# A change to a kernel

A Trainium2 kernel in Tile. Each change is traced through the code before it is run; then its result is given, and at the end why.

## The inputs

From the reference program:

~~~python
kernel_name = 'mk_cond_resid_d4_seqx_r4_e2dbf8'
~~~

The reference program's inputs, by name, type and shape:

~~~text
x: float32 [64, 64, 512]
itok_B_1_198: int32 [64]
itok_Bx257_0_4111: int32 [64, 257]
itok_B_37_3939: int32 [64]
itok_B_0_15: int32 [64]
itok_B_0_6: int32 [64]
L0_cond_weights: float32 [200, 64, 64]
L1_cond_Wq: float32 [512, 512]
L1_cond_Wk: float32 [256, 512]
L1_cond_Wv: float32 [256, 512]
L1_cond_Wo: float32 [512, 512]
L1_cond_q_norm_scale: float32 [64]
L1_cond_k_norm_scale: float32 [64]
L1_cond_k_blocks: float32 [4112, 4, 16, 64]
L1_cond_v_blocks: float32 [4112, 4, 16, 64]
L2_cond_W: float32 [16, 512, 512]
L2_cond_b: float32 [16, 512]
L3_cond_W: float32 [512, 512]
L3_cond_A: float32 [8, 16, 512]
L3_cond_Bm: float32 [8, 512, 16]
L3_cond_scalings: float32 [8]
~~~

## The kernel

This version passes the check below.

~~~python
from collections import deque
from contextlib import ExitStack, nullcontext
import numpy as np
import concourse.bass as bass
import concourse.tile as tile
from concourse import mybir
from concourse.masks import make_identity
from concourse._compat import with_exitstack
F32 = mybir.dt.float32
F16 = mybir.dt.float16
I32 = mybir.dt.int32
AF = mybir.ActivationFunctionType
ALU = mybir.AluOpType
AX = mybir.AxisListType
PSUM = bass.MemoryType.PSUM
DRAM = bass.MemoryType.DRAM
NB, T, D = 64, 64, 512
NPAIR = NB // 2
G, HD, BLOCK, NBLK = 4, 64, 16, 257
NKB = 4112
NW = 21
WIN = NW * BLOCK
NT3 = 3
TS = WIN // NT3
MOFF = 270
TWO_PI = 6.283185307179586
PI_LO = 3.1415925
C1 = 6.28125
C2 = float(np.float32(np.frombuffer(np.uint32(np.frombuffer(np.float32(TWO_PI - C1).tobytes(), np.uint32)[0] & 0xFFFFF000).tobytes(), np.float32)[0]))
C3 = float(TWO_PI - C1 - C2)
MAGIC = 12582912.0
WS = 64.0
def bc(ap, n, axis):
    a = ap.unsqueeze(axis)
    shape = list(a.shape)
    shape[axis] = n
    return a.to_broadcast(shape)
@with_exitstack
def body(ctx, tc, x, kvc, wq, wkv, wo, w3, at, bt, w2, b2, l0w, btwin, irow, icol, frow, fcol,
         c_lat, c_mask, out):
    nc = tc.nc
    V, S, P, PE = nc.vector, nc.scalar, nc.gpsimd, nc.tensor
    def pool(name, bufs, **kw):
        return ctx.enter_context(tc.tile_pool(name=name, bufs=bufs, **kw))
    const = pool("const", 1)
    dram = pool("dram", 1, space=DRAM)
    ps = {n: pool("ps_" + n, k, space=PSUM) for n, k in (("m", 3), ("q", 1), ("s", 1), ("p", 2), ("o", 1))}
    kvp = pool("kvp", 3)
    nr = pool("nr", 2)
    a2 = pool("a2", 2)
    vbuf = [const.tile([TS, 2, NT3, G, HD + 1], F16, name=f"v{j}") for j in range(3)]
    for t in vbuf:
        P.memset(t[:, 0, :, :, HD:], 1.0)
        P.memset(t[:, 1, :, :, HD:], 0.0)
    x1d = dram.tile([NPAIR * 128, 1024], F16, name="x1d")
    kvnew = dram.tile([NB * T, D], F32, name="kvnew")
    wblb = dram.tile([128, 3], F32, name="wblb")
    blkb = dram.tile([NB, NW], F32, name="blkb")
    ident = const.tile([128, 128], F32, name="ident")
    make_identity(nc, ident)
    cosT = const.tile([128, NPAIR, 32], F32, name="cosT")
    sinT = const.tile([128, NPAIR, 32], F32, name="sinT")
    base_i = const.tile([TS, NT3, NB], I32, name="base_i")
    over_i = const.tile([TS, NB, NT3], I32, name="over_i")
    moff = const.tile([1, NB], I32, name="moff")
    sel = const.tile([128, NB], F32, name="sel")
    biasT = const.tile([128, 4, NB], F32, name="biasT")
    ints = const.tile([128, 4, NB], I32, name="ints")
    cond, eids, kvl, aid = (ints[:, i, :] for i in range(4))
    qs_b = const.tile([128, 3, 32], F32, name="qs_b")
    ks_b = const.tile([128, 3, 32], F32, name="ks_b")
    w_q = const.tile([128, 2, 4, 512], F16, name="w_q")
    w_o = const.tile([128, 2, 4, 512], F16, name="w_o")
    w_3 = const.tile([128, 2, 4, 512], F16, name="w_3")
    a_t = const.tile([128, 2, 4, 128], F16, name="a_t")
    b_t = const.tile([128, 2, 512], F16, name="b_t")
    def split(dst_h, dst_l, src):
        S.copy(dst_h, src)
        V.tensor_tensor(dst_l, src, dst_h, ALU.subtract)
    def mm3(pst, lhs, rhs, n, start=True, stop=True):
        seq = [(c, a, b) for c in range(n) for a, b in ((0, 0), (0, 1), (1, 0))]
        for i, (c, a, b) in enumerate(seq):
            PE.matmul(pst, lhsT=lhs(a, c), rhs=rhs(b, c), start=start and i == 0,
                      stop=stop and i == len(seq) - 1)
    def rope_tabs(sc, pr, pl):
        ta = pl.tile([128, 2, 32], F32, name="ta", tag="ta")
        tb = pl.tile([128, 2, 32], F32, name="tb", tag="tb")
        P.tensor_tensor(tb[:, 0, :], sinT[:, pr], sc[:, 2, :], ALU.mult)
        P.tensor_tensor(tb[:, 1, :], sinT[:, pr], sc[:, 0, :], ALU.mult)
        P.tensor_tensor(ta, bc(cosT[:, pr], 2, 1), sc[:, 0:2, :], ALU.mult)
        return ta, tb
    def norm_rope(dst, src, nh, tabs, pl):
        d3 = dst.rearrange("p (h d) -> p h d", h=nh)
        s4 = src.rearrange("p (h a d) -> p h a d", h=nh, a=2)
        d4 = dst.rearrange("p (h a d) -> p h a d", h=nh, a=2)
        ta, tb = tabs
        sq = pl.tile([128, nh, 64], F32, name="sq", tag="sq")
        S.activation(sq.rearrange("p h d -> p (h d)"), src, AF.Square)
        rot = pl.tile([128, nh, 2, 32], F32, name="rot", tag="rot")
        P.tensor_tensor(rot, s4[:, :, ::-1, :], bc(tb, nh, 1), ALU.mult)
        st = pl.tile([128, 3, nh], F32, name="st", tag="st")
        ss, ri, t2 = st[:, 0], st[:, 1], st[:, 2]
        yield
        V.tensor_reduce(ss, sq, AX.X, ALU.add)
        V.tensor_scalar(ss, ss, 64.0e-6, None, ALU.add)
        S.activation(ri, ss, AF.Ln)
        S.activation(ri, ri, AF.Exp, scale=-0.5)
        yield
        V.tensor_tensor(d4, s4, bc(ta, nh, 1), ALU.mult)
        V.scalar_tensor_tensor(t2, ri, -0.5, ri, ALU.mult, ALU.mult)
        yield
        V.tensor_tensor(t2, t2, ss, ALU.mult)
        V.tensor_tensor(d4, d4, rot, ALU.add)
        yield
        V.scalar_tensor_tensor(ri, t2, 1.5, ri, ALU.add, ALU.mult)
        yield
        V.tensor_tensor(d3, d3, bc(ri, 64, 2), ALU.mult)
    dyn, kvs = [], {}
    def dyn_load(t, src, idx, hi):
        with (tc.issue_after(dyn[-1].ins) if dyn else nullcontext()):
            v = nc.sync.value_load(idx, min_val=0, max_val=hi)
        dyn.append(nc.sync.dma_start(out=t, in_=src(v)))
    def load_base(b):
        kv = kvs[b] = kvp.tile([TS, NT3, 512], F32, name="kv", tag="kv")
        for t in range(NT3):
            P.indirect_dma_start(out=kv[:, t, :], out_offset=None, in_=kvc,
                                 in_offset=bass.IndirectOffsetOnAxis(ap=base_i[:, t, b:b + 1], axis=0))
    def load_over(b):
        for t in range(NT3):
            P.indirect_dma_start(out=kvs[b][:, t, :], out_offset=None, in_=kvnew,
                                 in_offset=bass.IndirectOffsetOnAxis(ap=over_i[:, b, t:t + 1], axis=0),
                                 bounds_check=NB * T - 1, oob_is_err=False)
    with tc.tile_pool(name="wkv", bufs=1) as wkvp, tc.tile_pool(name="p1", bufs=3) as p1, \
            tc.tile_pool(name="pro", bufs=1) as pro, tc.tile_pool(name="prw", bufs=1) as prw, \
            tc.tile_pool(name="stg", bufs=1) as stg:
        w_kv = wkvp.tile([128, 2, 4, 512], F16, name="w_kv")
        def iota(t, pattern, base, cm):
            P.iota(t, pattern=pattern, base=base, channel_multiplier=cm, allow_small_or_imprecise_dtypes=True)
        def weight(dst, src, nm, diag=False):
            for c in range(0, 4, 2):
                n = src.shape[-1]
                t = stg.tile([128, 2, n], F32, name=nm, tag="wstage")
                nc.sync.dma_start(out=t, in_=src[:, c:c + 2, :])
                yield
                if diag:
                    for k in range(2):
                        sl = t[:, k, (c + k) * 128:(c + k + 1) * 128]
                        P.tensor_tensor(sl, sl, ident, ALU.add)
                S.activation(dst[:, 0, c:c + 2], t, AF.Copy, scale=WS)
                V.scalar_tensor_tensor(dst[:, 1, c:c + 2], t, WS, dst[:, 0, c:c + 2], ALU.mult, ALU.subtract)
                yield
        gens, kvns, xts, x1s, w0s = {}, {}, {}, {}, {}
        wz = [pro.tile([128, 128], F32, name=f"wz{j}") for j in range(3)]
        for t in wz:
            P.memset(t, 0.0)
        tcol = pro.tile([128, 1], F32, name="tcol")
        for j in range(2):
            iota(tcol[j * 64:(j + 1) * 64, :], [[0, 1]], 0, 1)
        hpi = pro.tile([128, 1], F32, name="hpi")
        P.memset(hpi, TWO_PI / 4)
        def ph_load(pr):
            xt = xts[pr] = p1.tile([128, D], F32, name="xt", tag="xt", bufs=5)
            nc.sync.dma_start(out=xt, in_=x[pr * 128:(pr + 1) * 128, :])
            w0 = w0s[pr] = p1.tile([128, 64], F32, name="w0", tag="w0", bufs=5)
            P.indirect_dma_start(out=w0, out_offset=None, in_=l0w,
                                 in_offset=bass.IndirectOffsetOnAxis(ap=l0i[:, pr:pr + 1], axis=0))
        nc.sync.dma_start(out=ints.rearrange("p i b -> p (i b)"), in_=irow.to_broadcast([128, 4 * NB]))
        frt = pro.tile([128, 160], F32, name="frt")
        nc.scalar.dma_start(out=frt, in_=frow.to_broadcast([128, 160]))
        def by_half(dst, src, op, operand):
            for j in range(2):
                sl = slice(j * 64, (j + 1) * 64)
                op(dst[sl, :], src[sl, :].rearrange("p (a two) -> p a two", two=2)[:, :, j], operand[sl, :])
        l0f = pro.tile([128, NPAIR], F32, name="l0f")
        by_half(l0f, cond, lambda d, i, t: V.tensor_scalar(d, i, 64.0, t, ALU.mult, ALU.add), tcol)
        l0i = pro.tile([128, NPAIR], I32, name="l0i")
        V.tensor_copy(l0i, l0f)
        ph_load(0)
        wk = weight(w_kv, wkv.rearrange("(c p) n -> p c n", p=128), "t_kv")
        next(wk)
        ph_load(1)
        fc = pro.tile([128, 53], F32, name="fc")
        nc.scalar.dma_start(out=fc, in_=fcol)
        ict = pro.tile([128, 4], I32, name="ict")
        nc.scalar.dma_start(out=ict, in_=icol)
        posf = pro.tile([128, NPAIR], F32, name="posf")
        by_half(posf, kvl, lambda d, i, t: V.tensor_scalar(d, i, t, None, ALU.add), tcol)
        ang = prw.tile([128, NPAIR, 32], F32, name="ang", tag="z")
        V.tensor_tensor(ang, bc(posf, 32, 2), bc(frt[:, 128:160], NPAIR, 1), ALU.mult)
        trn = prw.tile([128, NPAIR, 32], F32, name="trn", tag="gm")
        V.tensor_scalar(trn, ang, 1.0 / TWO_PI, MAGIC, ALU.mult, ALU.add)
        V.tensor_scalar(trn, trn, MAGIC, None, ALU.subtract)
        for cst in (C1, C2, C3):
            V.scalar_tensor_tensor(ang, trn, -cst, ang, ALU.mult, ALU.add)
        V.tensor_scalar(ang, ang, PI_LO, -PI_LO, ALU.min, ALU.max)
        S.activation(sinT, ang, AF.Sin)
        S.activation(trn, ang, AF.Abs)
        sin2 = S.activation(cosT, trn, AF.Sin, scale=-1.0, bias=hpi)
        with tc.issue_after(sin2.ins):
            S.preload_act_table_set("natural_log_exp_and_others")
        for i, t in enumerate((qs_b, ks_b)):
            V.tensor_scalar(t[:, 0:2, :].rearrange("p a d -> p (a d)"), frt[:, i * 64:(i + 1) * 64], 1.0, 8.0,
                            ALU.add, ALU.mult)
            V.tensor_scalar(t[:, 2, :], t[:, 1, :], -1.0, None, ALU.mult)
        def side():
            def window(src_i, n, nm):
                sbi = pro.tile([128, n], I32, name="sbi" + nm)
                pf = pro.tile([128, n], F32, name="pf" + nm)
                V.tensor_copy(pf, src_i)
                V.tensor_scalar(sbi, pf, -255.0, 0.0, ALU.add, ALU.max)
                V.tensor_scalar(sbi, sbi, 4, None, ALU.arith_shift_right)
                sbf = pro.tile([128, n], F32, name="sbf" + nm)
                V.tensor_copy(sbf, sbi)
                return pf, sbf
            pfb, sbb = window(kvl, NB, "b")
            delta = pro.tile([1, NB], F32, name="delta")
            V.scalar_tensor_tensor(delta, sbb[0:1, :], -16.0, pfb[0:1, :], ALU.mult, ALU.add)
            V.tensor_scalar(moff, delta, -1.0, float(MOFF), ALU.mult, ALU.add)
            yield
            kv2_i = ict[:, 2:3]
            b257, i2c, bcol, cw = fc[:, 0:1], fc[:, 1:2], fc[:, 2:3], fc[:, 3:51]
            pf2, sb2 = window(kv2_i, 1, "p")
            gi = pro.tile([128, 2], I32, name="gi")
            V.tensor_tensor(gi[:, 0:1], sb2, b257, ALU.add)
            slot_i = pro.tile([128, 1], I32, name="slot_i")
            V.tensor_scalar(slot_i, kv2_i, 4, None, ALU.arith_shift_right)
            slot_f = pro.tile([128, 1], F32, name="slot_f")
            V.tensor_copy(slot_f, slot_i)
            rof = pro.tile([128, 1], F32, name="rof")
            V.scalar_tensor_tensor(rof, slot_f, -16.0, pf2, ALU.mult, ALU.add)
            V.tensor_tensor(slot_f, slot_f, i2c, ALU.add)
            V.tensor_tensor(gi[:, 1:2], slot_f, b257, ALU.add)
            blk_i = pro.tile([NB, NW], I32, name="blk_i")
            wrb_i = pro.tile([128, NW], I32, name="wrb_i")
            P.indirect_dma_start(out=blk_i, out_offset=None, in_=btwin,
                                 in_offset=bass.IndirectOffsetOnAxis(ap=gi[0:NB, 0:1], axis=0))
            P.indirect_dma_start(out=wrb_i, out_offset=None, in_=btwin,
                                 in_offset=bass.IndirectOffsetOnAxis(ap=gi[:, 1:2], axis=0))
            yield
            yield
            blkf = pro.tile([NB, NW], F32, name="blkf")
            V.tensor_copy(blkf, blk_i)
            rowid = pro.tile([NB, NW, BLOCK], F32, name="rowid")
            offr = pro.tile([NB, BLOCK], F32, name="offr")
            iota(offr, [[1, BLOCK]], 0, 0)
            V.scalar_tensor_tensor(rowid, bc(blkf, BLOCK, 2), 16.0, bc(offr, NW, 1), ALU.mult, ALU.add)
            bps = ps["o"].tile([TS, NT3, NB], F32, name="bps", tag="o")
            for t in range(NT3):
                PE.transpose(bps[:, t, :], rowid[:, t * 7:(t + 1) * 7, :].rearrange("b j o -> b (j o)"),
                             ident[:NB, :NB])
            V.tensor_copy(base_i, bps)
            yield
            wbl = pro.tile([128, 3], F32, name="wbl")
            V.tensor_copy(wbl, wrb_i[:, 0:5:2])
            nc.scalar.dma_start(out=wblb, in_=wbl)
            nc.scalar.dma_start(out=blkb, in_=blkf)
            code = pro.tile([128, 3, BLOCK], F32, name="code")
            codef = code.rearrange("p i o -> p (i o)")
            tloc = pro.tile([128, 48], F32, name="tloc")
            V.tensor_scalar(tloc, cw, rof, None, ALU.subtract)
            ok = pro.tile([128, 3, BLOCK], F32, name="ok")
            okf = ok.rearrange("p i o -> p (i o)")
            V.tensor_scalar(okf, tloc, 0.0, None, ALU.is_ge)
            V.scalar_tensor_tensor(okf, tloc, 63.0, okf, ALU.is_le, ALU.mult)
            V.scalar_tensor_tensor(codef, tloc, bcol, okf, ALU.add, ALU.mult)
            yield
            wrow = pro.tile([128, 384], F32, name="wrow")
            nc.scalar.dma_start(out=wrow, in_=wblb.rearrange("a b -> (a b)").unsqueeze(0).to_broadcast([128, 384]))
            blkr = pro.tile([128, NB * NT3, 7], F32, name="blkr")
            nc.scalar.dma_start(out=blkr.rearrange("p a b -> p (a b)"),
                                in_=blkb.rearrange("a b -> (a b)").unsqueeze(0).to_broadcast([128, NB * NW]))
            over = pro.tile([128, 3, 128, 3], F32, name="over")
            nc.scalar.dma_start(out=over, in_=c_lat)
            yield
            for it in range(3):
                ov = over[:, it].rearrange("p a b -> p (a b)")
                V.scalar_tensor_tensor(ov, wrow, wbl[:, it:it + 1], ov, ALU.is_equal, ALU.mult)
                yield
            cps = ps["o"].tile([128, 3, BLOCK], F32, name="cps", tag="o")
            for it in range(3):
                for k in range(3):
                    PE.matmul(cps[:, it, :], lhsT=over[:, k, :, it], rhs=ok[:, k, :], start=(k == 0), stop=(k == 2))
            V.scalar_tensor_tensor(codef, cps.rearrange("p i o -> p (i o)"), 0.0, codef, ALU.is_equal, ALU.mult)
            yield
            vps = ps["o"].tile([TS, NB * NT3], F32, name="vps", tag="o")
            for it in range(3):
                z = prw.tile([128, 8, 128], F32, name="z", tag="z")
                P.memset(z, 0.0)
                V.tensor_copy(z[:, 0:7, 0:BLOCK], bc(code[:, it, :], 7, 1))
                gm = prw.tile([128, NB * NT3, 7], F32, name="gm", tag="gm")
                V.tensor_scalar(gm, blkr, wbl[:, it:it + 1], None, ALU.is_equal)
                zf = z.rearrange("p a b -> p (a b)")
                for j in range(7):
                    PE.matmul(vps, lhsT=zf[:, j * TS:(j + 1) * TS], rhs=gm[:, :, j],
                              start=(it == 0 and j == 0), stop=(it == 2 and j == 6))
                yield
            none = pro.tile([TS, NB * NT3], F32, name="none")
            V.tensor_scalar(none, vps, 0.0, 1.0e6, ALU.is_equal, ALU.mult)
            V.scalar_tensor_tensor(over_i.rearrange("p a b -> p (a b)"), vps, -1.0, none, ALU.add, ALU.add)
            yield
            bg = pro.tile([NB, D], F32, name="bg")
            P.indirect_dma_start(out=bg, out_offset=None, in_=b2,
                                 in_offset=bass.IndirectOffsetOnAxis(ap=ict[0:NB, 1:2], axis=0))
            adf = pro.tile([128, NB], F32, name="adf")
            V.tensor_copy(adf, aid)
            V.tensor_scalar(fc[:, 52:53], fc[:, 52:53], 1.0 / WS, None, ALU.mult)
            V.tensor_scalar(sel, adf, fc[:, 51:52], fc[:, 52:53], ALU.is_equal, ALU.mult)
            yield
            bgp = ps["o"].tile([128, 4, NB], F32, name="bgp", tag="o")
            for c in range(4):
                PE.transpose(bgp[:, c, :], bg[:, c * 128:(c + 1) * 128], ident[:NB, :NB])
            yield
            V.tensor_copy(biasT, bgp)
            yield from weight(w_q, wq.rearrange("(c p) n -> p c n", p=128), "t_q")
            for b in range(3):
                load_base(b)
                yield
            yield from weight(w_o, wo.rearrange("(c p) n -> p c n", p=128), "t_o")
            yield from weight(w_3, w3.rearrange("(c p) n -> p c n", p=128), "t_3", diag=True)
            yield from weight(a_t, at.rearrange("(c p) n -> p c n", p=128), "t_a")
            yield from weight(b_t.rearrange("p h (c n) -> p h c n", c=4), bt.rearrange("p (c n) -> p c n", c=4), "t_b")
        sd = side()
        def ph_wb(pr):
            for j in range(2):
                sl = slice(j * 64, (j + 1) * 64)
                P.tensor_tensor(wz[pr % 3][sl, sl], w0s[pr][sl, :], ident[sl, sl], ALU.add)
            w0s.pop(pr)
        def ph_x(pr):
            xt, wb = xts.pop(pr), wz[pr % 3]
            xps = ps["s"].tile([128, 4, 128], F32, name="xps", tag="s")
            for c in range(4):
                PE.matmul(xps[:, c, :], lhsT=xt[:, c * 128:(c + 1) * 128], rhs=wb, start=True, stop=True)
            x1 = x1s[pr] = p1.tile([128, 2, 4, 128], F16, name="x1", tag="x1")
            split(x1[:, 0], x1[:, 1], xps)
            nc.sync.dma_start(out=x1d[pr * 128:(pr + 1) * 128, :], in_=x1.rearrange("p h c t -> p (h c t)"))
        def ph_kv(pr):
            kps = ps["m"].tile([128, 512], F32, name="kps", tag="m")
            x1 = x1s.pop(pr)
            mm3(kps, lambda h, c: x1[:, h, c, :], lambda h, c: w_kv[:, h, c, :], 4)
            raw = p1.tile([128, 256], F32, name="raw", tag="raw")
            S.activation(raw, kps[:, 0:256], AF.Copy, scale=1.0 / WS)
            kvn = kvns[pr] = p1.tile([128, 512], F32, name="kvn", tag="kvn", bufs=4)
            S.activation(kvn[:, 256:512], kps[:, 256:512], AF.Copy, scale=1.0 / WS)
            gens[pr] = norm_rope(kvn[:, 0:256], raw, 4, rope_tabs(ks_b, pr, p1), p1)
            next(gens[pr])
        def ph_out(pr):
            for _ in gens.pop(pr):
                pass
            nc.sync.dma_start(out=kvnew[pr * 128:(pr + 1) * 128, :], in_=kvns.pop(pr))
        next(wk)
        ph_load(2)
        next(wk)
        ph_wb(0)
        ph_load(3)
        ph_x(0)
        next(wk)
        ph_wb(1)
        for i in range(0, NPAIR + 2):
            if i + 4 < NPAIR:
                ph_load(i + 4)
            if i + 1 < NPAIR:
                ph_x(i + 1)
            if i + 2 < NPAIR:
                ph_wb(i + 2)
            if i < NPAIR:
                ph_kv(i)
            if 0 <= i - 1 < NPAIR:
                next(gens[i - 1])
            next(sd, None)
            if 0 <= i - 2 < NPAIR:
                ph_out(i - 2)
            next(sd, None)
        for _ in sd:
            pass
    w2p = pool("w2p", 4)
    a3 = pool("a3", 2)
    def load_w2(b):
        w = w2s[b] = w2p.tile([128, 4, 512], F32, name="w2t", tag="w2t")
        dyn_load(w, lambda v: w2[bass.ds(v, 1)].rearrange("e p c n -> p (e c) n"), eids[0:1, b:b + 1], 15)
    def load_mask(b):
        m = masks[b] = a2.tile([128, WIN], F32, name="madd", tag="madd")
        dyn_load(m, lambda v: c_mask[:, bass.ds(v, WIN)], moff[0:1, b:b + 1], MOFF)
    def load_x1(pr):
        xs[pr] = a2.tile([128, 2, 4, 128], F16, name="xs", tag="xs", bufs=4)
        nc.sync.dma_start(out=xs[pr].rearrange("p h c t -> p (h c t)"), in_=x1d[pr * 128:(pr + 1) * 128, :])
    pend = deque()
    def flush(n):
        for _ in range(n):
            pend.popleft()()
    def split_later(dst_h, dst_l, src):
        S.copy(dst_h, src)
        pend.append(lambda: V.tensor_tensor(dst_l, src, dst_h, ALU.subtract))
    def q_steps(pr):
        qT = qTs[pr] = a2.tile([128, 2, 2, 2, 2, 64], F16, name="qT", tag="qT", bufs=3)
        x1 = xs[pr]
        tabs = rope_tabs(qs_b, pr, nr)
        qps = ps["q"].tile([128, 512], F32, name="qps", tag="q")
        for c in range(4):
            mm3(qps, lambda h, _: x1[:, h, c, :], lambda h, _: w_q[:, h, c, :], 1, start=c == 0, stop=c == 3)
            if c < 3:
                yield
        qs = nr.tile([128, 512], F32, name="qs", tag="qs", bufs=1)
        S.activation(qs, qps, AF.Copy, scale=1.0 / WS)
        yield
        qr = nr.tile([128, 512], F32, name="qr", tag="qr", bufs=1)
        for _ in norm_rope(qr, qs, 8, tabs, nr):
            yield
        yield
        tps = ps["q"].tile([128, 2, 2, 2, 64], F32, name="tps", tag="q")
        for c in range(4):
            PE.transpose(tps[:, c // 2, :, c % 2, :], qr[:, c * 128:(c + 1) * 128], ident)
        split_later(qT[:, 0], qT[:, 1], tps)
        yield
    def k_part(b, gp):
        kv = kvs[b]
        if gp == 0:
            kTs[b] = a2.tile([128, 2, 2, WIN], F16, name="kT", tag="kT", bufs=3)
        kT = kTs[b]
        kps = ps["m"].tile([128, WIN], F32, name="kTp", tag="m")
        for t in range(NT3):
            PE.transpose(kps[:, t * TS:(t + 1) * TS], kv[:, t, gp * 128:(gp + 1) * 128], ident[:TS, :TS])
        split_later(kT[:, 0, gp], kT[:, 1, gp], kps)
    def v_part(b):
        v = vs[b] = vbuf[b % 3]
        kv5 = kvs[b][:, :, 256:512].rearrange("p t (g d) -> p t g d", g=G)
        S.copy(v[:, 0, :, :, 0:HD], kv5)
        P.tensor_tensor(v[:, 1, :, :, 0:HD], kv5, v[:, 0, :, :, 0:HD], ALU.subtract)
    def o_steps(b):
        pr, b2i = divmod(b, 2)
        on = ons.pop(b)
        if b2i == 0:
            oTs[pr] = a3.tile([128, 2, 4, 128], F16, name="oT", tag="oT")
        oT = oTs[pr]
        otp = ps["m"].tile([128, 2, 128], F32, name="otp", tag="m")
        for gp in range(2):
            PE.transpose(otp[:, gp, :], on[:, 2 * gp:2 * gp + 2, :].rearrange("p g d -> p (g d)"), ident)
        sl = slice(b2i * 64, (b2i + 1) * 64)
        split_later(oT[:, 0, :, sl], oT[:, 1, :, sl], otp.rearrange("p a (h t) -> p (a h) t", h=2))
    def tail_steps(pr):
        x1 = xs.pop(pr)
        x2T = a3.tile([128, 4, 128], F32, name="x2T", tag="x2T")
        x2p = a3.tile([128, 4, 128], F32, name="x2p", tag="x2p")
        P.tensor_tensor(x2p, x1[:, 0], x1[:, 1], ALU.add)
        yield
        oT = oTs.pop(pr)
        wps = ps["m"].tile([128, 4, 128], F32, name="wops", tag="m")
        for oc in range(4):
            mm3(wps[:, oc, :], lambda h, c: w_o[:, h, c, oc * 128:(oc + 1) * 128], lambda h, c: oT[:, h, c, :], 4)
            if oc == 3:
                V.scalar_tensor_tensor(x2T, wps, 1.0 / WS, x2p, ALU.mult, ALU.add)
                P.tensor_tensor(x2p.rearrange("p c (b t) -> p c b t", b=2),
                                x2T.rearrange("p c (b t) -> p c b t", b=2),
                                bc(biasT[:, :, 2 * pr:2 * pr + 2], 64, 3), ALU.add)
            yield
        w2t = (w2s.pop(2 * pr), w2s.pop(2 * pr + 1))
        lps = ps["m"].tile([128, 512], F32, name="l2ps", tag="m")
        for c in range(4):
            for b2i in range(2):
                ts = slice(b2i * 64, (b2i + 1) * 64)
                PE.matmul(lps[ts, :], lhsT=x2T[:, c, ts], rhs=w2t[b2i][:, c, :], start=(c == 0), stop=(c == 3))
            if c < 3:
                yield
        x3n = a3.tile([128, 512], F32, name="x3n", tag="x3n", bufs=1)
        S.copy(x3n, lps)
        yield
        tps = ps["m"].tile([128, 4, 128], F32, name="x3ps", tag="m")
        for c in range(4):
            PE.transpose(tps[:, c, :], x3n[:, c * 128:(c + 1) * 128], ident)
        x3f = x2T
        V.tensor_tensor(x3f, tps, x2p, ALU.add)
        x3 = a3.tile([128, 2, 4, 128], F16, name="x3", tag="x3", bufs=1)
        split_later(x3[:, 0], x3[:, 1], x3f)
        yield
        xps = ps["m"].tile([128, 2, 64], F32, name="xaps", tag="m")
        mm3(xps.rearrange("p a b -> p (a b)"), lambda h, c: a_t[:, h, c, :], lambda h, c: x3[:, h, c, :], 4)
        xaf = a3.tile([128, 2, 64], F32, name="xaf", tag="xaf", bufs=1)
        V.tensor_tensor(xaf, xps, bc(sel[:, 2 * pr:2 * pr + 2], 64, 2), ALU.mult)
        xa = a3.tile([128, 2, 128], F16, name="xa", tag="xa", bufs=1)
        split_later(xa[:, 0], xa[:, 1], xaf.rearrange("p a b -> p (a b)"))
        yield
        yps = ps["m"].tile([128, 512], F32, name="yps", tag="m")
        for c in range(4):
            mm3(yps, lambda h, _: x3[:, h, c, :], lambda h, _: w_3[:, h, c, :], 1, start=c == 0, stop=False)
            yield
        mm3(yps, lambda h, c: xa[:, h, :], lambda h, c: b_t[:, h, :], 1, start=False)
        y = a3.tile([128, 512], F32, name="y", tag="y", bufs=1)
        S.activation(y, yps, AF.Copy, scale=1.0 / WS)
        nc.sync.dma_start(out=out[pr * 128:(pr + 1) * 128, :], in_=y)
        yield
    qTs, oTs, w2s, masks, kTs, sms, mxs, pTs, opss, vs, xs, ons, tails = ({} for _ in range(13))
    def st_scores(u):
        b, g = divmod(u, 4)
        gp, g2 = divmod(g, 2)
        rs = slice(g2 * 64, (g2 + 1) * 64)
        qT = qTs[b // 2]
        sps = ps["s"].tile([128, WIN], F32, name="sps", tag="s")
        for i, (a, k) in enumerate(((0, 0), (0, 1), (1, 0))):
            PE.matmul(sps, lhsT=qT[rs, a, gp, b % 2].rearrange("p h t -> p (h t)"), rhs=kTs[b][rs, k, gp, :],
                      start=(i == 0), stop=(i == 2))
        sm = sms[u] = a2.tile([128, WIN], F32, name="sm", tag="sm", bufs=LEAD)
        mx = mxs[u] = a2.tile([128, 1], F32, name="mx", tag="mx", bufs=6)
        V.tensor_tensor_reduce(out=sm, in0=sps, in1=masks[b], scale=-1.0 / 16, scalar=3.0e38, op0=ALU.add,
                               op1=ALU.min, accum_out=mx)
    def st_exp(u):
        S.activation(sms[u], sms[u], AF.Exp, bias=mxs.pop(u), scale=-1.0)
    def st_pt(u):
        sm = sms.pop(u)
        pps = ps["p"].tile([TS, NT3, 128], F32, name="pps", tag="p")
        for t in range(NT3):
            PE.transpose(pps[:, t, :], sm[:, t * TS:(t + 1) * TS], ident)
        pT = pTs[u] = a2.tile([TS, 2, NT3, 128], F16, name="pT", tag="pT", bufs=3)
        split_later(pT[:, 0], pT[:, 1], pps)
    def st_av(u):
        b, g = divmod(u, 4)
        if g == 0:
            opss[b] = ps["o"].tile([128, G, HD + 1], F32, name="ops", tag="o")
        ops, pT, v = opss[b], pTs.pop(u), vs[b]
        mm3(ops[:, g, :], lambda h, t: pT[:, h, t, :], lambda h, t: v[:, h, t, g, :], NT3)
        if g == 3:
            ops = opss.pop(b)
            rs = a2.tile([128, G, 1], F32, name="rs", tag="rs")
            V.reciprocal(rs, ops[:, :, HD:])
            on = ons[b] = a3.tile([128, G, HD], F32, name="on", tag="on")
            V.tensor_tensor(on, ops[:, :, 0:HD], rs.to_broadcast([128, G, HD]), ALU.mult)
    SLOTS = ("u", "oq", "u", "kt", "t", "t", "kt", "q", "q", "t", "tv", "t",
             "t", "q", "o", "kt", "sq", "q", "kq", "tq", "tq", "tq", "tvq", "")
    qgen = {}
    def slot(i):
        pr, j = divmod(i, 24)
        n = len(pend)
        for c in SLOTS[j]:
            if c == "o":
                b = 2 * pr - 1 + (j >= 12)
                if 0 <= b < NB:
                    o_steps(b)
            elif c in "stu":
                p = pr - "stu".index(c)
                if 0 <= p < NPAIR:
                    if p not in tails:
                        tails[p] = tail_steps(p)
                    next(tails[p], None)
            elif c == "q":
                p = pr + 2 if j > 1 else pr + 1
                if 2 <= p < NPAIR:
                    if p not in qgen:
                        qgen[p] = q_steps(p)
                    next(qgen[p], None)
            elif c in "kv":
                b = 2 * pr + 1 + (j >= 12) + KB
                if KB + 1 <= b < NB:
                    k_part(b, int(j % 12 == 6)) if c == "k" else v_part(b)
        flush(n)
    LEAD = 4
    KB = 1
    NU = NB * 4
    load_x1(0)
    load_x1(1)
    for b in range(2):
        load_over(b)
    for b in range(2):
        load_mask(b)
    for pr in range(2):
        for _ in q_steps(pr):
            flush(len(pend))
    for b in range(KB + 1):
        for gp in range(2):
            k_part(b, gp)
            flush(len(pend))
        v_part(b)
    ctx.enter_context(tc.manual_schedule(engines={e.engine for e in (V, P)}))
    for u in range(-LEAD, NU + 9):
        s = u + LEAD
        b, g = divmod(s, 4)
        if s < NU:
            if g == 0:
                if b % 2 == 0 and b // 2 + 2 < NPAIR:
                    load_x1(b // 2 + 2)
                if b + 2 < NB:
                    if b:
                        load_base(b + 2)
                    load_over(b + 2)
                    load_mask(b + 2)
                load_w2(b)
            n = len(pend)
            st_scores(s)
            flush(n)
        if 0 <= u + LEAD - 1 < NU:
            st_exp(u + LEAD - 1)
        slot(3 * u)
        n = len(pend)
        if 0 <= u + 1 < NU:
            st_pt(u + 1)
        flush(n)
        slot(3 * u + 1)
        if 0 <= u < NU:
            st_av(u)
        slot(3 * u + 2)
    flush(len(pend))
def _layout(i):
    f = lambda n: np.asarray(i[n])
    c = np.ascontiguousarray
    perm = np.array([((2 * gp + g2) * 2 + hh) * 64 + d for gp in range(2) for hh in range(2)
                     for g2 in range(2) for d in range(64)])
    ints = np.stack([f(n) for n in ("itok_B_1_198", "itok_B_0_15", "itok_B_37_3939", "itok_B_0_6")]).astype(np.int32)
    tab = f("itok_Bx257_0_4111").astype(np.int32)
    tabp = np.concatenate([tab, np.repeat(tab[:, -1:], NW, 1)], 1)
    win = np.lib.stride_tricks.sliding_window_view(tabp, NW, axis=1)[:, :NBLK]
    kv = np.concatenate([f("L1_cond_k_blocks").transpose(0, 2, 1, 3), f("L1_cond_v_blocks").transpose(0, 2, 1, 3)],
                        axis=2)
    p = np.arange(128)
    cbw = np.zeros((128, 51), np.float32)
    cbw[:, 0] = (p % 64) * NBLK
    cbw[:, 1] = p // 64
    cbw[:, 2] = (p % 64) * 64 + 1
    j = np.arange(48)[None]
    cbw[:, 3:] = 16 * (j // 16 * 2 + p[:, None] // 64) + j % 16
    order = (p[:, None] % 64 * 8 + np.arange(3)[None] * 2 + p[:, None] // 64).reshape(-1)
    later = (order.reshape(128, 3, 1) > order).astype(np.float32).reshape(128, 3, 128, 3)
    inv = (np.float32(1.0) / np.power(np.float32(10000.0), np.arange(32, dtype=np.float32) / np.float32(32))).astype(np.float32)
    d = np.arange(MOFF + WIN)[None] - MOFF - (p % 64)[:, None]
    mask = np.where((d <= 0) & (d > -256), 0.0, -1.0e30).astype(np.float32)
    return {
        "x": f("x").reshape(NB * T, D),
        "kvc": kv.reshape(NKB * BLOCK, 512),
        "wq": f("L1_cond_Wq")[perm].T,
        "wkv": np.concatenate([f("L1_cond_Wk"), f("L1_cond_Wv")], 0).T,
        "wo": f("L1_cond_Wo")[:, perm].T,
        "w3": f("L3_cond_W").T,
        "at": f("L3_cond_A").reshape(128, 512).T,
        "bt": f("L3_cond_Bm").transpose(0, 2, 1).reshape(128, 512),
        "w2": f("L2_cond_W").reshape(16, 4, 128, 512).transpose(0, 2, 1, 3),
        "b2": f("L2_cond_b"),
        "l0w": f("L0_cond_weights").reshape(200 * 64, 64),
        "btwin": win.reshape(NB * NBLK, NW),
        "irow": ints.reshape(1, 4 * NB),
        "icol": np.tile(ints.T, (2, 1)),
        "frow": np.concatenate([f("L1_cond_q_norm_scale"), f("L1_cond_k_norm_scale"), inv]).reshape(1, 160),
        "fcol": np.concatenate([cbw, (p // 16).astype(np.float32).reshape(128, 1),
                                np.repeat(f("L3_cond_scalings"), 16).reshape(128, 1)], 1),
        "c_lat": later,
        "c_mask": mask,
    }
def kernel(**inputs):
    import concourse.bacc as _bacc
    import concourse.tile as _tile
    from concourse.bass_utils import run_bass_kernel_spmd as _run
    nc = _bacc.Bacc("TRN2", target_bir_lowering=False, num_devices=1)
    arrays, args = {}, []
    for name, a in _layout(inputs).items():
        a = np.ascontiguousarray(a)
        arrays[f"in_{name}_dram"] = a
        args.append(nc.dram_tensor(f"in_{name}_dram", a.shape, mybir.dt.from_np(a.dtype), kind="ExternalInput").ap())
    out = nc.dram_tensor("out_0_dram", (NB * T, D), F32, kind="ExternalOutput").ap()
    with _tile.TileContext(nc) as tc:
        body(tc, *args, out)
    r = _run(nc, [arrays], core_ids=[0])
    return r.results[0]["out_0_dram"].reshape(NB, T, D)
~~~

## The check

Each version is built for the chip and then run in the instruction-level simulator with its race detector on. The run must end, and the outputs must be finite and agree with the reference within bounds. A version can fail by a data race, a semaphore race, a deadlock, NaN or inf, wrong values, a read of memory that it has not written, or a refusal by the build. The simulator fills memory that was never written with NaN and refuses most reads of bytes that still belong to an earlier tile. Tile gives a tile its slot at its first write; tiles of one tag take their slots in the order in which the code first writes them, while other ready work may be reordered; a deadlock over slots is found when the kernel is built.

## Change 1, to the kernel above

~~~diff
--- before.py
+++ after.py
@@ -30,6 +30,7 @@
 C3 = float(TWO_PI - C1 - C2)
 MAGIC = 12582912.0
 WS = 64.0
+EPS = 64.0e-6
 def bc(ap, n, axis):
     a = ap.unsqueeze(axis)
     shape = list(a.shape)
@@ -52,6 +53,8 @@
     for t in vbuf:
         P.memset(t[:, 0, :, :, HD:], 1.0)
         P.memset(t[:, 1, :, :, HD:], 0.0)
+    eps = const.tile([128, 1], F32, name="eps")
+    P.memset(eps, EPS)
     x1d = dram.tile([NPAIR * 128, 1024], F16, name="x1d")
     kvnew = dram.tile([NB * T, D], F32, name="kvnew")
     wblb = dram.tile([128, 3], F32, name="wblb")
@@ -89,27 +92,31 @@
         P.tensor_tensor(tb[:, 1, :], sinT[:, pr], sc[:, 0, :], ALU.mult)
         P.tensor_tensor(ta, bc(cosT[:, pr], 2, 1), sc[:, 0:2, :], ALU.mult)
         return ta, tb
-    def norm_rope(dst, src, nh, tabs, pl):
+    def norm_rope(dst, src, nh, tabs, pl, rot_on, acc):
         d3 = dst.rearrange("p (h d) -> p h d", h=nh)
         s4 = src.rearrange("p (h a d) -> p h a d", h=nh, a=2)
         d4 = dst.rearrange("p (h a d) -> p h a d", h=nh, a=2)
         ta, tb = tabs
         sq = pl.tile([128, nh, 64], F32, name="sq", tag="sq")
-        S.activation(sq.rearrange("p h d -> p (h d)"), src, AF.Square)
         rot = pl.tile([128, nh, 2, 32], F32, name="rot", tag="rot")
-        P.tensor_tensor(rot, s4[:, :, ::-1, :], bc(tb, nh, 1), ALU.mult)
         st = pl.tile([128, 3, nh], F32, name="st", tag="st")
         ss, ri, t2 = st[:, 0], st[:, 1], st[:, 2]
-        yield
-        V.tensor_reduce(ss, sq, AX.X, ALU.add)
-        V.tensor_scalar(ss, ss, 64.0e-6, None, ALU.add)
-        S.activation(ri, ss, AF.Ln)
+        if acc:
+            for h in range(nh):
+                S.activation(sq[:, h, :], src[:, h * 64:(h + 1) * 64], AF.Square, accum_out=ss[:, h:h + 1])
+        else:
+            S.activation(sq.rearrange("p h d -> p (h d)"), src, AF.Square)
+        rot_on.tensor_tensor(rot, s4[:, :, ::-1, :], bc(tb, nh, 1), ALU.mult)
+        yield
+        if not acc:
+            V.tensor_reduce(ss, sq, AX.X, ALU.add)
+        S.activation(ri, ss, AF.Ln, bias=eps)
         S.activation(ri, ri, AF.Exp, scale=-0.5)
         yield
         V.tensor_tensor(d4, s4, bc(ta, nh, 1), ALU.mult)
         V.scalar_tensor_tensor(t2, ri, -0.5, ri, ALU.mult, ALU.mult)
         yield
-        V.tensor_tensor(t2, t2, ss, ALU.mult)
+        V.scalar_tensor_tensor(t2, ss, EPS, t2, ALU.add, ALU.mult)
         V.tensor_tensor(d4, d4, rot, ALU.add)
         yield
         V.scalar_tensor_tensor(ri, t2, 1.5, ri, ALU.add, ALU.mult)
@@ -130,6 +137,8 @@
             P.indirect_dma_start(out=kvs[b][:, t, :], out_offset=None, in_=kvnew,
                                  in_offset=bass.IndirectOffsetOnAxis(ap=over_i[:, b, t:t + 1], axis=0),
                                  bounds_check=NB * T - 1, oob_is_err=False)
+    man = ExitStack()
+    man.enter_context(tc.manual_schedule(engines={e.engine for e in (V, S, P, PE)}))
     with tc.tile_pool(name="wkv", bufs=1) as wkvp, tc.tile_pool(name="p1", bufs=3) as p1, \
             tc.tile_pool(name="pro", bufs=1) as pro, tc.tile_pool(name="prw", bufs=1) as prw, \
             tc.tile_pool(name="stg", bufs=1) as stg:
@@ -149,7 +158,7 @@
                 S.activation(dst[:, 0, c:c + 2], t, AF.Copy, scale=WS)
                 V.scalar_tensor_tensor(dst[:, 1, c:c + 2], t, WS, dst[:, 0, c:c + 2], ALU.mult, ALU.subtract)
                 yield
-        gens, kvns, xts, x1s, w0s = {}, {}, {}, {}, {}
+        gens, kvns, xts, x1s, w0s, tabs = {}, {}, {}, {}, {}, {}
         wz = [pro.tile([128, 128], F32, name=f"wz{j}") for j in range(3)]
         for t in wz:
             P.memset(t, 0.0)
@@ -159,8 +168,9 @@
         hpi = pro.tile([128, 1], F32, name="hpi")
         P.memset(hpi, TWO_PI / 4)
         def ph_load(pr):
-            xt = xts[pr] = p1.tile([128, D], F32, name="xt", tag="xt", bufs=5)
+            xt = xts[pr] = p1.tile([128, D], F32, name="xt", tag="xt", bufs=4)
             nc.sync.dma_start(out=xt, in_=x[pr * 128:(pr + 1) * 128, :])
+        def ph_w0(pr):
             w0 = w0s[pr] = p1.tile([128, 64], F32, name="w0", tag="w0", bufs=5)
             P.indirect_dma_start(out=w0, out_offset=None, in_=l0w,
                                  in_offset=bass.IndirectOffsetOnAxis(ap=l0i[:, pr:pr + 1], axis=0))
@@ -175,6 +185,8 @@
         by_half(l0f, cond, lambda d, i, t: V.tensor_scalar(d, i, 64.0, t, ALU.mult, ALU.add), tcol)
         l0i = pro.tile([128, NPAIR], I32, name="l0i")
         V.tensor_copy(l0i, l0f)
+        for pr in range(4):
+            ph_w0(pr)
         ph_load(0)
         wk = weight(w_kv, wkv.rearrange("(c p) n -> p c n", p=128), "t_kv")
         next(wk)
@@ -321,10 +333,20 @@
             yield from weight(b_t.rearrange("p h (c n) -> p h c n", c=4), bt.rearrange("p (c n) -> p c n", c=4), "t_b")
         sd = side()
         def ph_wb(pr):
+            w0 = w0s.pop(pr)
+            ta = p1.tile([128, 2, 32], F32, name="ta", tag="ta", bufs=4)
+            tb = p1.tile([128, 2, 32], F32, name="tb", tag="tb")
+            tabs[pr] = ta, tb
+            last = {}
             for j in range(2):
                 sl = slice(j * 64, (j + 1) * 64)
-                P.tensor_tensor(wz[pr % 3][sl, sl], w0s[pr][sl, :], ident[sl, sl], ALU.add)
-            w0s.pop(pr)
+                i = P.tensor_tensor(wz[pr % 3][sl, sl], w0[sl, :], ident[sl, sl], ALU.add)
+                k = P.tensor_tensor(tb[:, j, :], sinT[:, pr], ks_b[:, 2 * (1 - j), :], ALU.mult)
+                if j:
+                    tc.declare_no_dep(i.ins, last["i"].ins, reason="disjoint partitions")
+                    tc.declare_no_dep(k.ins, last["k"].ins, reason="disjoint columns")
+                last = {"i": i, "k": k}
+            P.tensor_tensor(ta, bc(cosT[:, pr], 2, 1), ks_b[:, 0:2, :], ALU.mult)
         def ph_x(pr):
             xt, wb = xts.pop(pr), wz[pr % 3]
             xps = ps["s"].tile([128, 4, 128], F32, name="xps", tag="s")
@@ -341,7 +363,7 @@
             S.activation(raw, kps[:, 0:256], AF.Copy, scale=1.0 / WS)
             kvn = kvns[pr] = p1.tile([128, 512], F32, name="kvn", tag="kvn", bufs=4)
             S.activation(kvn[:, 256:512], kps[:, 256:512], AF.Copy, scale=1.0 / WS)
-            gens[pr] = norm_rope(kvn[:, 0:256], raw, 4, rope_tabs(ks_b, pr, p1), p1)
+            gens[pr] = norm_rope(kvn[:, 0:256], raw, 4, tabs.pop(pr), p1, V, True)
             next(gens[pr])
         def ph_out(pr):
             for _ in gens.pop(pr):
@@ -362,6 +384,8 @@
                 ph_x(i + 1)
             if i + 2 < NPAIR:
                 ph_wb(i + 2)
+            if i + 4 < NPAIR:
+                ph_w0(i + 4)
             if i < NPAIR:
                 ph_kv(i)
             if 0 <= i - 1 < NPAIR:
@@ -372,6 +396,7 @@
             next(sd, None)
         for _ in sd:
             pass
+    man.close()
     w2p = pool("w2p", 4)
     a3 = pool("a3", 2)
     def load_w2(b):
@@ -403,7 +428,7 @@
         S.activation(qs, qps, AF.Copy, scale=1.0 / WS)
         yield
         qr = nr.tile([128, 512], F32, name="qr", tag="qr", bufs=1)
-        for _ in norm_rope(qr, qs, 8, tabs, nr):
+        for _ in norm_rope(qr, qs, 8, tabs, nr, P, False):
             yield
         yield
         tps = ps["q"].tile([128, 2, 2, 2, 64], F32, name="tps", tag="q")
~~~

### Trace

1. The diff by hunk.
   - `EPS` is a float. `eps` is a [128,1] F32 const tile, memset on Pool.
   - `norm_rope` gains `rot_on` and `acc`. It gets a per-head Square with `accum_out`, Ln with `bias=eps`, and `(ss+EPS)*t2`.
   - `man` puts V, S, P and PE under a manual schedule for the first phase. It closes before `w2p`.
   - Tag `xt` goes from 5 to 4 slots. The `w0` gather moves to `ph_w0`, still 5 slots, with four issued up front.
   - `ph_wb` now also makes `ta` (`bufs=4`) and `tb` (pool default 3), with two `declare_no_dep` pairs.
   - `ph_kv` takes `tabs.pop(pr)`, V for `rot`, and `acc=True`. The loop calls `ph_w0(i + 4)`. `q_steps` passes `P, False`.

2. Arithmetic. Formerly `ss` held the sum plus 64e-6. Now `ss` is the bare sum, Ln computes `ln(1*ss+eps)`, and the Newton step uses `V.scalar_tensor_tensor(t2, ss, EPS, t2, ALU.add, ALU.mult)`, which is (ss+EPS)*t2. With t2 = -0.5*ri*ri the result is as before. `eps` covers 128 partitions and is memset before any use. The values agree.

3. Does `accum_out` fill every column of `ss`? With `nh` = 4, h = 0..3 writes `ss[:, 0:1]` through `ss[:, 3:4]`, each over 64 elements of `raw` in SBUF. The Trainium skill's page "ScalarE activation tables: per-element evaluation and per-set limits" says the accumulator output adds the fp32 results along the free dimension. For `acc=False`, `tensor_reduce` writes all 8 columns. Both paths write `ss` before Ln reads it.

4. `rot` on V takes `raw` and `tb`, both SBUF tiles starting at partition 0, so the start quadrants agree. For `q_steps` it stays on Pool, with `qs` in SBUF. Both placements are legal.

5. The `declare_no_dep` pairs. The first pair writes `wz[0:64,0:64]` and `wz[64:128,64:128]`, which are disjoint partitions. The second writes `tb[:,0,:]` and `tb[:,1,:]`, which are disjoint columns. The index `2 * (1 - j)` gives 2 and then 0, matching `rope_tabs`. At most an edge between the two writers is dropped. Neither reads what the other writes, and later readers keep edges to both. No race follows.

6. `xt` with 4 slots. The prologue loads 0..3. In trip i, `ph_load(i + 4)` needs the slot of xt(i), read by `ph_x(i)` in trip i-1, or before the loop for i=0. At i=0, xt(4) takes xt(0)'s slot, already consumed in order; the last load, xt(31) at i=27, takes xt(27)'s slot, read in trip 26. That reuse is sound.

7. `w0` with 5 slots. `ph_w0(0..3)` come after `l0i` is written. In trip i, `ph_wb(i+2)` reads w0(i+2) before `ph_w0(i+4)`, so three at most are live. The tile exists before `w0s.pop`: w0(4) comes at i=0 and is used at i=2. `wz[(i+2)%3]` reuses the slot read by `ph_x(i-1)` in trip i-2. Both close.

8. `tb` with 3 slots. tb(i+2) is written in trip i. tb(i-1) was last read by `rot` in `ph_kv(i-1)`, in trip i-1. The tiles live at the write are tb(i), tb(i+1) and the new one, so 3 is enough.

9. `ta` with 4 slots: how long is ta(pr) live? It is written by `ph_wb(pr)` in trip pr-2. Its reader is `V.tensor_tensor(d4, s4, bc(ta, nh, 1), ALU.mult)`, after the second `yield`. `ph_kv(pr)` runs the generator to the first yield in trip pr, and `next(gens[i - 1])` runs it to the second in trip pr+1. `ph_out(pr)` runs the remainder in trip pr+2. In trip i, `ph_wb(i + 2)` therefore writes ta(i+2) while ta(i-2), ta(i-1), ta(i) and ta(i+1) are all unread. That is five tiles over four slots, and ta(i-2) is read only later in the same trip.

10. First trips. i=0 writes ta(2) and i=1 writes ta(3), so four slots are filled. At i=2, ta(4) needs ta(0)'s slot, and Pool waits for V's read in `ph_out(0)`. Can V reach it without Pool's later work? Before it V has the subtract of `ph_x(3)` (its `wz` from trip 1), `rot` of `ph_kv(2)` (tb(2) from trip 0), and one `side` step.

11. Counting `side` steps at two a trip. i=0: steps 1 and 2 (the gathers). i=1: an empty step, then the step with `iota(offr...)` and `rowid`, before any slot is short. i=2: the `wbl`/`code` step, V and scalar DMAs only, then the broadcast loads. i=3: `over` for it=0 and it=1. i=4: it=2, then `cps`. None of the steps placed before `ph_out` in trips 2 to 4 gives Pool work that V needs, so Pool is merely delayed there.

12. i=5. The first `next(sd, None)` runs the first `vps` trip: `P.memset(z, 0.0)`, then `V.tensor_copy(z[:, 0:7, 0:BLOCK], bc(code[:, it, :], 7, 1))`. This precedes `ph_out(3)`.
   - Pool order: the ta(7) write from `ph_wb(7)`, the `ph_w0(9)` gather, then `memset z`.
   - V order: `rot` of `ph_kv(5)`, `tensor_copy z`, `gm`, then the ta(3) read in `ph_out(3)`.
   - Slots hold ta(3), ta(4), ta(5), ta(6). The earliest to go free is ta(3)'s.

   The ta(7) write waits for V's ta(3) read. That read is behind `tensor_copy z`, which waits for `memset z`, which is behind the ta(7) write on Pool.

13. Could either engine step around the cycle? `manual_schedule(engines={e.engine for e in (V, S, P, PE)})` wraps this whole phase, so the code's order holds on Pool and V. The `z` overlap is real, since partitions 0..127 and columns 0..15 are written by both. No other `ta` slot exists. The ring closes at i=5. Later trips, such as the i=6 second `z`, are not reached.

14. Weighing. Arithmetic, `declare_no_dep`, `xt`, `w0` and `tb` hold. The `ta` lifetime exceeds its slots by one, and the manual order turns that shortage into a cycle through `z` at i=5 on every schedule. The forecast is a slot deadlock found while building.

Verdict before the run: it deadlocks (chance of passing: 7 in 100).

### Result

The version deadlocked.

~~~text
DeadlockException: Deadlock detected!
Tile t_q_907 (needed by I-908, InstDMACopy from kernel.py::152) is waiting for a slot of tag 'wstage' of pool 'stg' (bufs=1); all of that tag's slots are held by t_q_847.
Tile madd_2370 (needed by I-2380, InstDMACopy from kernel.py::129) is waiting for a slot of tag 'madd' (without tag= or offset=, a tile's tag is its name) of pool 'a2' (bufs=2); all of that tag's slots are held by madd_2219, madd_2230.
Tile xs_3031 (needed by I-3032, InstDMACopy from kernel.py::410) is waiting for a slot of tag 'xs' (without tag= or offset=, a tile's tag is its name) of pool 'a2' (bufs=4); all of that tag's slots are held by xs_2197, xs_2199, xs_2359, xs_2600.
Tile ta_587 (needed by I-593, InstTensorTensor from kernel.py::349) is waiting for a slot of tag 'ta' (without tag= or offset=, a tile's tag is its name) of pool 'p1' (bufs=4); all of that tag's slots are held by ta_328, ta_388, ta_461, ta_519.
Tile xt_728 (needed by I-729, InstDMACopy from kernel.py::172) is waiting for a slot of tag 'xt' (without tag= or offset=, a tile's tag is its name) of pool 'p1' (bufs=4); all of that tag's slots are held by xt_450, xt_508, xt_576, xt_657.
If the tiles on a line above must be live at the same time, raise bufs= for their tag or give some of them another tag.
  line 679, in kernel: with _tile.TileContext(nc) as tc:
~~~

## Trying a fix

Steps 9, 12 and 13 found this fault. The message's `ta_587` is the trace's ta(7), wanted in trip 5; `ta_328`, `ta_388`, `ta_461` and `ta_519`, ta(3) to ta(6), hold all `bufs=4`. The `wstage`, `madd`, `xs` and `xt` lines are likely followers of that ring. One repair is to give the fifth live `ta` its slot.

~~~diff
--- before.py
+++ after.py
@@ -335,5 +335,5 @@
         def ph_wb(pr):
             w0 = w0s.pop(pr)
-            ta = p1.tile([128, 2, 32], F32, name="ta", tag="ta", bufs=4)
+            ta = p1.tile([128, 2, 32], F32, name="ta", tag="ta", bufs=5)
             tb = p1.tile([128, 2, 32], F32, name="tb", tag="tb")
             tabs[pr] = ta, tb
~~~

With five slots ta(i+2) takes the slot of ta(i-3), read by `ph_out(i - 3)` in trip i-1, so Pool no longer waits for a read that stands behind `memset z`. The extra slot costs 256 bytes a partition, against 2048 saved on `xt`. `raw`, `rot` and `st` each need exactly their three slots, and `kvn` has four. What remains is a fault in the manual order, or a race, that the deadlock hid. Chance of passing: 86 in 100.

The patched version passed the check.

The run confirms the fifth `ta` slot. It cures the fault, adds no ordering and keeps all of change 1, for 256 bytes a partition; the patched version was not run on a chip. One phrase is too broad: "no longer waits for a read that stands behind `memset z`". In trip 6 ta(8) still waits for ta(3)'s read, but the `memset z` before that read was issued in trip 5.

## Why change 1 failed

The rule comes from the check's text and the code: under `manual_schedule` Pool and V keep code order, and a tile takes its slot at its first write, so a blocked write holds back everything behind it on its engine. The kernel before change 1 called `rope_tabs` inside `ph_kv`, so only three `ta` were live on three slots, and this phase was not under a manual schedule.

On a chip. The build stops while the instructions are being ordered, so no program exists and nothing reaches a chip.

The trace in hindsight. Step 9 decided it by counting five live `ta` tiles, and steps 12 and 13 placed the ring at trip 5. The pass with one more slot bears the count out.

Step 7's "so three at most are live" holds within a trip but leaves out the prologue. Four `w0` tiles are issued before `ph_wb(0)`, and within the loop at most two are unread after each gather. Five slots still suffice, so its conclusion stands.

Step 13 is false in an aside, "the i=6 second `z`": the second `z` (it=1) comes in trip 5 after `ph_out(3)`, and trip 6 makes the third. The ring does not rest on it.

The failing build stopped before the arithmetic and the `declare_no_dep` pairs could run. The patched version keeps those lines, and `xt`, `w0` and `tb` with the same slots, and it passed the check.

To carry over. When a tile's write is moved to an earlier pipeline stage under a manual schedule, count the tiles from the new write to the last read behind each `yield`. If that exceeds `bufs`, look in the engines' fixed orders for something the reader's engine needs from behind the blocked write.
